# A change to a kernel

A Trainium2 kernel in Tile for eight cores. Each change is traced through the code before it is run; then its result is given, and at the end why.

## The inputs

From the reference program:

~~~python
kernel_name = 'mk_macaron_d2_jaxref_r8_5182d2'
~~~

The reference program's inputs, by name, type and shape, before any split over the cores:

~~~text
L0_attn_hidden_states: bfloat16 [2, 1024, 256]
L0_attn_Wq: bfloat16 [256, 256]
L0_attn_Wk: bfloat16 [256, 256]
L0_attn_Wv: bfloat16 [256, 256]
L0_attn_Wo: bfloat16 [256, 256]
L0_ffn_proj1: bfloat16 [1024, 256]
L0_ffn_proj1_bias: bfloat16 [1024]
L0_ffn_proj2: bfloat16 [256, 1024]
L0_ffn_proj2_bias: bfloat16 [256]
L0_ffn_gate_w: bfloat16 [256, 8]
L1_attn_Wq: bfloat16 [2048, 256]
L1_attn_Wk: bfloat16 [512, 256]
L1_attn_Wv: bfloat16 [512, 256]
L1_attn_Wo: bfloat16 [256, 2048]
L1_attn_bo: bfloat16 [256]
L1_ffn_W1: bfloat16 [6, 1024, 256]
L1_ffn_B1: bfloat16 [6, 1024]
L1_ffn_W2: bfloat16 [6, 256, 1024]
L1_ffn_B2: bfloat16 [6, 256]
L1_ffn_LN_G: bfloat16 [5, 256]
L1_ffn_LN_B: bfloat16 [5, 256]
~~~

## The kernel

This version passes the check below. Parts that the changes do not touch are left out, as marked.

~~~python
import numpy as np
import ml_dtypes
from contextlib import ExitStack
from concourse import mybir, bass
from concourse.masks import make_identity
dt = mybir.dt
AF = mybir.ActivationFunctionType
ALU = mybir.AluOpType
AX = mybir.AxisListType
BF = dt.bfloat16
F32 = dt.float32
EPS = 1e-5
BETA = 0.5
LO, HI = 1e-20, 1e20
def input_shard_spec():
    return {}
def _tables():
    t = np.arange(8)[:, None] + 8 * np.arange(128)[None, :]
    p = np.arange(128)
# ... lines 20 to 52 stand in the diff
            return pp.tile(shape, dtype, name="T", tag="T", bufs=2)
        def W(shape, dtype, tag, bufs=2):
            return wp.tile(shape, dtype, name=tag, tag=tag, bufs=bufs)
# ... lines 56 to 64 stand in the diff
        nc.scalar.dma_start(out=xb[:], in_=Xv[bass.ds(pida, 1)].rearrange("j p b d -> (j p) b d"))
        p1r = ap0.tile([1, 1024], BF, name="p1r")
# ... lines 67 to 93 stand in the diff
        G.memset(nhalf[:], -0.5)
        ones = cp.tile([128, 1], F32, name="ones")
        G.memset(ones[:], 1.0)
        stl = [cp.tile([128, 9], F32, name=f"st{k}") for k in range(4)]
        for k in range(4):
            V.memset(stl[k][:, 6:8], 0.0)
            V.memset(stl[k][:, 8:9], 256.0 * EPS)
        wz = ap0.tile([128, 512], BF, name="wz")
# ... lines 102 to 115 stand in the diff
        nb1 = [cp.tile([128, 256], BF, name=f"nb1_{b}") for b in range(2)]
        def ln_hat(src, nh=None):
            st = stl[cnt[0] % 4]
            cnt[0] += 1
            mv = W([128, 2], F32, "mv", 4)
            rs = W([128, 1], F32, "rs", 4)
            V.bn_stats(out=st[:, 0:6], in_=src)
            V.bn_aggr(out=mv[:], in_=st[:])
            G.tensor_tensor(out=rs[:], in0=mv[:, 1:2], in1=nhalf[:], op=ALU.pow)
            if nh is None:
                nh = W([128, 256], BF, "nh", 4)
            V.tensor_scalar(out=nh[:], in0=src, scalar1=mv[:, 0:1], scalar2=rs[:],
                            op0=ALU.subtract, op1=ALU.mult)
            return nh
        def to_T(nh, dst):
            evac(trans(nh), dst, None)
        def evac(tp, dst=None, off=BETA):
            if dst is None:
                dst = W([128, 2, 128], BF, "nT")[:]
            if off is None:
                V.tensor_copy(out=dst, in_=tp[:])
            else:
                V.tensor_scalar(out=dst, in0=tp[:], scalar1=off, scalar2=None, op0=ALU.add)
            return dst
        def trans(nh):
            tp = TP([128, 2, 128])
# ... lines 142 to 158 stand in the diff
            T.matmul(out=y[:], lhsT=idn[:], rhs=nb, start=True, stop=False)
            for hc in range(6):
                T.matmul(out=y[:], lhsT=hT[:, hc, :], rhs=w2[:, hc, :], start=False, stop=False)
            return y
        def mm2b(y, hT, w2):
            for hc in range(6, 8):
                T.matmul(out=y[:], lhsT=hT[:, hc, :], rhs=w2[:, hc, :], start=False, stop=hc == 7)
# ... lines 166 to 177 stand in the diff
            mm2b(y, hT, w2)
            post(t, y)
        def post_mid(i, nh_out=None, nb_out=None):
            def f(t, y):
                d = st_[t]
# ... lines 183 to 189 stand in the diff
                else:
                    add()
            return f
        def start1(t, src, nh_out=None, nb_out=None):
            d = st_[t]
# ... lines 195 to 201 stand in the diff
            return f
        def then(f, g):
            def h(t, y):
                f(t, y)
                g(t)
# ... lines 207 to 217 stand in the diff
            V.tensor_scalar(out=ok[:], in0=sums, scalar1=LO, scalar2=None, op0=ALU.is_gt)
            V.scalar_tensor_tensor(out=ok[:], in0=sums, scalar=HI, in1=ok[:], op0=ALU.is_lt, op1=ALU.mult)
            okr = W([128, 1], F32, "okr", 1)
            V.tensor_reduce(out=okr[:], in_=ok[:], axis=AX.X, op=ALU.add)
            f = TP([1, 1], F32)
            T.matmul(out=f[:], lhsT=okr[:], rhs=ones[:], start=True, stop=True)
            fi = W([1, 1], dt.int32, "fi", 1)
            V.tensor_copy(out=fi[:], in_=f[:])
            return fi
        def load_flag(fi, n):
            _, (v,) = nc.values_load_multi_w_load_instructions(
                fi[:], min_val=0, max_val=n * 128, skip_runtime_bounds_check_because="a count of n*128 flags")
# ... lines 230 to 240 stand in the diff
            V.tensor_scalar(out=sm, in0=sm, scalar1=mx[:], scalar2=None, op0=ALU.subtract)
            S.activation(out=p, in_=sm, func=AF.Exp, scale=scale)
            for half in range(2):
                tp = TP([128, 4, 128])
                for j in range(4):
                    T.transpose(out=tp[:, j, :], in_=p[:, (half * 4 + j) * 128:(half * 4 + j + 1) * 128],
                                identity=idn[:])
                V.tensor_copy(out=pt[:, half * 4:half * 4 + 4, :], in_=tp[:])
            c = Y([128, nd + 1])
            for kb in range(8):
                T.matmul(out=c[:], lhsT=pt[:, kb, :], rhs=vf[:, kb, :], start=kb == 0, stop=kb == 7)
            rc = W([128, 1], F32, "rcf", 1)
            V.reciprocal(out=rc[:], in_=c[:, nd:nd + 1])
            return c, rc
        def scratch(t0, t1, t2, t3, nd):
            fp = {"sm": t0.bitcast(F32), "kf": t1[:, 0:1024], "mneg": t1[:, 1024:2048],
                  "p": t2[:, 0:1024], "pt": t2[:, 1024:2048].rearrange("p (k f) -> p k f", f=128),
                  "qf": t3[:, 0:128], "cf": t3[:, 128:256],
                  "vf": t3[:, 256:256 + 8 * (nd + 1)].rearrange("p (k f) -> p k f", k=8)}
            V.tensor_scalar(out=fp["mneg"], in0=m01[:], scalar1=1.0, scalar2=3e38,
                            op0=ALU.subtract, op1=ALU.mult)
            return fp
        ap = ap0
        KG = ap.tile([128, 2, 8, 2, 128], BF, name="KG")
        VG = ap.tile([128, 2, 8, 272], BF, name="VG")
        P0 = [ap.tile([128, 16, 128], BF, name=f"P0_{k}") for k in range(8)]
# ... lines 267 to 273 stand in the diff
        wkR = ap.tile([128, 2, 256], BF, name="wkR")
        wqR = ap.tile([128, 2, 256], BF, name="wqR")
        for b in range(2):
            G.memset(va[b][:, :, 16:17], 1.0)
# ... lines 278 to 301 stand in the diff
        sel = ap0.tile([6, 6, 128], BF, name="sel")
        def prep_vec():
            gps = TP([128, 20])
            T.transpose(out=gps[:], in_=vecg[:], identity=idn[:20, :20])
            V.memset(gT[:, :, 0:1], 1.0)
            V.memset(lT[:, :, 0:1], -1.0 / 256.0)
            for k in range(2):
                V.tensor_copy(out=gT[:, k, 1:6], in_=gps[:, k:10:2])
                V.scalar_tensor_tensor(out=lT[:, k, 1:6], in0=gps[:, 10 + k:20:2], scalar=1.0 / BETA,
                                       in1=gT[:, k, 1:6], op0=ALU.mult, op1=ALU.subtract)
            V.tensor_scalar(out=lT[:, :, 1:6], in0=lT[:, :, 1:6], scalar1=1.0 / 256.0, scalar2=None, op0=ALU.mult)
            V.tensor_copy(out=Lm[:], in_=lT[:].rearrange("p k n -> p (k n)").unsqueeze(2).to_broadcast([128, 12, 128]))
            V.tensor_scalar(out=sel[:], in0=idn[0:6, 0:6].unsqueeze(2).to_broadcast([6, 6, 128]),
                            scalar1=1.0 / (256.0 * BETA), scalar2=None, op0=ALU.mult)
        def prep_blk(i):
            for half in range(2):
                sl = slice(half * 512, half * 512 + 512)
                aps = TP([128, 512], F32)
                for k in range(2):
                    T.matmul(out=aps[:], lhsT=Lm[:, 6 * k + i, :], rhs=W1T[i][:, k, sl], start=k == 0, stop=False)
                T.matmul(out=aps[:], lhsT=sel[:, i, :], rhs=b1r[:, sl], start=False, stop=True)
                for k in range(2):
                    V.scalar_tensor_tensor(out=W1T[i][:, k, sl], in0=W1T[i][:, k, sl], scalar=gT[:, k, i:i + 1],
# ... lines 325 to 337 stand in the diff
            V.tensor_tensor(out=t2[:], in0=ps[:, 2:4, :], in1=sinb, op=ALU.mult)
# ... lines 339 to 353 stand in the diff
                for a in range(8):
                    n += cc.remote_dma_broadcast_einops(
# ... lines 356 to 373 stand in the diff
                cc.wait_inc(cc.sems[2 * b + 1], incs[2 * b + 1], acquire=[VG[:, b]])
        table(AF.Exp)
# ... lines 376 to 383 stand in the diff
        nc.sync.dma_start(out=G_b[:], in_=ins["L1_ffn_LN_G"][:, :].partition_broadcast(128))
        LB1 = cp.tile([128, 5, 256], BF, name="LB1")
        nc.sync.dma_start(out=LB1[:], in_=ins["L1_ffn_LN_B"][:, :].partition_broadcast(128))
        for i in range(6):
            W2T.append(wT(ins["L1_ffn_W2"][i], 8, 256, f"W2T{i}"))
        wk1 = wT(ins["L1_attn_Wk"], 2, 512, "wk1")
        wv1 = wT(ins["L1_attn_Wv"], 2, 512, "wv1")
        wq1 = wT(ins["L1_attn_Wq"], 2, 2048, "wq1")
        wo1 = wT(ins["L1_attn_Wo"], 16, 256, "wo1")
        nc.sync.dma_start(out=m01[:], in_=full_d[bass.ds(pids, 1)].rearrange("j p f -> (j p) f"))
        bo_b = cp.tile([128, 256], BF, name="bo_b")
        nc.sync.dma_start(out=bo_b[:], in_=ins["L1_attn_bo"][:].partition_broadcast(128))
        B2_0 = cp.tile([128, 256], BF, name="B2_0")
        xc, xd = xt[1], xt[2]
        def wo0(b):
            cT = W([128, 2, 128], BF, "nT")
            to_T(ctx0[:, b], cT[:])
            y = Y([128, 256])
# ... lines 402 to 431 stand in the diff
            V.reciprocal(out=rc[:], in_=sums0[:, b, :])
            V.tensor_tensor(out=ctx0[:, b].rearrange("p (h e) -> p h e", e=16), in0=Cv[:, :, 0:16],
                            in1=rc[:].unsqueeze(2).to_broadcast([128, 16, 16]), op=ALU.mult)
            if b == 0:
                G.tensor_copy(out=B2_0[:], in_=B2_b[:, 0, :])
                G.tensor_tensor(out=LB1[:], in0=LB1[:], in1=B2_b[:, 1:6, :], op=ALU.add)
            wo0(b)
            start0(b, xc[b])
            if b == 0:
                ready(0)
        fi = flag_branch(sums0[:].rearrange("p b h -> p (b h)"), 32)
        table(AF.Gelu)
        def ffn0_pair(other):
            fin = then(resid(xd, xc), lambda t: start1(t, xd[t], nh1, nb1))
            half_step(0, p1T, p2T, fin, other)
            half_step(1, p1T, p2T, fin)
        ffn0_pair(lambda: ready(1))
        v = load_flag(fi, 32)
        with tc.If(v != 32 * 128, preferred_fallthrough_block=False):
            fp = scratch(*[P0[k][:].rearrange("p h q -> p (h q)") for k in range(4)], 16)
            with tc.For_i(0, 2) as lb:
                with tc.For_i(0, 2) as ld:
# ... lines 454 to 461 stand in the diff
                        V.tensor_scalar(out=ctx0[:, bass.ds(lb, 1), bass.ds((ld * 8 + lh) * 16, 16)]
                                        .rearrange("p b e -> p (b e)"), in0=c[:, 0:16],
                                        scalar1=rcf[:], scalar2=None, op0=ALU.mult)
            for b in range(2):
                wo0(b)
            for b in range(2):
                start0(b, xc[b])
                ready(b)
            ffn0_pair(None)
        es0.close()
        xe, xf = xt[0], xt[1]
        ap = cp
        es1 = ExitStack()
        ap = es1.enter_context(tc.sbuf_pool(name="a1", bufs=1))
        KG = ap.tile([128, 2, 8, 4, 128], BF, name="K1G")
        VG = ap.tile([128, 2, 8, 516], BF, name="V1G")
        RO, RS = [], []
        o = 0
        for kb in range(8):
            RO.append(o)
            RS.append(4 * (128 - 32 * (kb // 2)))
            o += RS[-1]
        NP = 3
        P1 = [ap.tile([128, o], BF, name=f"P1_{k}") for k in range(NP)]
        va = [ap.tile([128, 4, 129], BF, name=f"va1_{b}") for b in range(2)]
        nT2 = ap.tile([128, 2, 2, 128], BF, name="nT2")
        kT = [ap.tile([128, 4, 128], BF, name=f"k1T{b}") for b in range(2)]
        Q1 = ap.tile([128, 4, 2, 128, 4], BF, name="Q1")
        KB = ap.tile([128, 2, 4, 8, 8, 16], BF, name="KB1")
# ... lines 491 to 519 stand in the diff
                incs.append(cc.remote_dma_broadcast_einops(
                    KG[:, b], kT[b][:], remote_sem=cc.sems[2 * b], repeat="R p b f -> S p R b f"))
                n = 0
                for a in range(8):
                    n += cc.remote_dma_broadcast_einops(
                        VG[:, b, a, :], va[b][16 * a:16 * a + 16].rearrange("p h e -> p (h e)"),
                        remote_sem=cc.sems[2 * b + 1], repeat="R r f -> S (R r) f")
                incs.append(n)
            for b in range(2):
                G.memset(va[b][:, :, 128:129], 1.0)
            with tc.manual_schedule(engines=ALL):
                restore()
                ready(0)
                fin = then(resid(xe, xd), lambda t: st_[t].update(nh=ln_hat(xe[t])))
                for i in range(6):
                    pf = post_mid(i) if i < 5 else fin
                    half_step(0, W1T[i], W2T[i], pf, lambda: ready(1))
                    half_step(1, W1T[i], W2T[i], pf,
                              (lambda: ready(0)) if i < 5 else (lambda: to_T(st_[0]["nh"], nT2[:, :, 0, :])))
            kv1(0)
            send1(0)
            to_T(st_[1]["nh"], nT2[:, :, 1, :])
# ... lines 542 to 545 left out
            for k in range(NP):
                for kb in range(1, 8, 2):
                    G.memset(P1[k][:, RO[kb]:RO[kb] + 64], 0.0)
            for b in range(2):
                cc.wait_inc(cc.sems[2 * b], incs[2 * b], acquire=[KG[:, b]])
                cc.wait_inc(cc.sems[2 * b + 1], incs[2 * b + 1], acquire=[VG[:, b]])
        table(AF.Exp)
        def wo1f(b):
            xp = W([128, 256], F32, "xp")
            V.tensor_tensor(out=xp[:], in0=xe[b], in1=bo_b[:], op=ALU.add)
            y = Y([128, 256])
            for h in range(16):
                T.matmul(out=y[:], lhsT=cT1[:, h // 4, b, :, h % 4], rhs=wo1[:, h, :],
                         start=h == 0, stop=h == 15)
            V.tensor_tensor(out=xf[b], in0=y[:], in1=xp[:], op=ALU.add)
        for b in range(2):
            for kv in range(4):
                V.tensor_copy(out=KB[:, b, kv].rearrange("p k R r -> p R k r"),
                              in_=KG[:, b, :, kv, :].rearrange("p R (k r) -> p R k r", r=16))
            for kv in range(4):
                u = b * 4 + kv
# ... lines 567 to 579 stand in the diff
                for mm in range(2):
                    C = Y([128, 2, 129])
                    for mi in range(2):
                        m = mm * 2 + mi
                        for kb in range(2 * m + 2):
                            o = RO[kb] + (m - kb // 2) * 128
                            T.matmul(out=C[:, mi, :], lhsT=P[:, o:o + 128],
                                     rhs=VG[:, b, kb, 129 * kv:129 * kv + 129],
                                     start=kb == 0, stop=kb == 2 * m + 1)
                    V.tensor_copy(out=sums1[:, u, 2 * mm:2 * mm + 2], in_=C[:, :, 128])
                    V.reciprocal(out=rc[:, 2 * mm:2 * mm + 2], in_=sums1[:, u, 2 * mm:2 * mm + 2])
                    V.tensor_tensor(out=ctx[:, 2 * mm:2 * mm + 2, :], in0=C[:, :, 0:128],
                                    in1=rc[:, 2 * mm:2 * mm + 2].unsqueeze(2).to_broadcast([128, 2, 128]),
                                    op=ALU.mult)
                tp = TP([128, 4, 128])
                for m in range(4):
                    T.transpose(out=tp[:, m, :], in_=ctx[:, m, :], identity=idn[:])
                V.tensor_copy(out=cT1[:, kv, b].rearrange("p q g -> p (q g)"),
# ... lines 598 to 600 left out
            if b == 0:
                ready(0)
        fi = flag_branch(sums1[:].rearrange("p b h -> p (b h)"), 32)
        table(AF.Gelu)
        def blk0_pair(other):
            half_step(0, W1T[0], W2T[0], post_mid(0, nh1, nb1), other)
            half_step(1, W1T[0], W2T[0], post_mid(0, nh1, nb1))
        blk0_pair(lambda: ready(1))
        v = load_flag(fi, 32)
        with tc.If(v != 32 * 128, preferred_fallthrough_block=False):
            fp = scratch(*[P1[k][:, 0:2048] for k in range(3)], KG[:, 0].rearrange("p a b c -> p (a b c)"), 128)
            with tc.For_i(0, 2) as lb:
                with tc.For_i(0, 4) as lk:
                    V.tensor_copy(out=fp["kf"], in_=KB[:, bass.ds(lb, 1), bass.ds(lk, 1)]
                                  .rearrange("p b d k R r -> p (b d k R r)"))
                    V.tensor_copy(out=fp["vf"], in_=VG[:, bass.ds(lb, 1), :, bass.ds(lk * 129, 129)]
                                  .rearrange("p b k e -> p (b k) e"))
                    with tc.For_i(0, 4) as lg:
                        V.tensor_copy(out=fp["qf"], in_=Q1[:, bass.ds(lk, 1), bass.ds(lb, 1), :, bass.ds(lg, 1)]
                                      .rearrange("p k b q g -> p (k b q g)"))
                        c, rcf = safe_head(fp, 1.0, 128)
                        V.tensor_scalar(out=fp["cf"], in0=c[:, 0:128], scalar1=rcf[:], scalar2=None, op0=ALU.mult)
                        tp = TP([128, 128])
                        T.transpose(out=tp[:], in_=fp["cf"], identity=idn[:])
                        V.tensor_copy(out=cT1[:, bass.ds(lk, 1), bass.ds(lb, 1), :, bass.ds(lg, 1)]
# ... lines 626 to 628 left out
            for b in range(2):
                start1(b, xf[b])
                ready(b)
# ... lines 632 to 634 left out
        fpool = esf.enter_context(tc.sbuf_pool(name="fin", bufs=1))
# ... lines 636 to 638 left out
        with tc.collective(replica_groups=GRP, shared_outs=[OG[0][:], OG[1][:]], sems=2) as cc:
            with tc.manual_schedule(engines=ALL):
                restore()
                ready(0)
                for i in range(1, 6):
                    pf = post_mid(i) if i < 5 else resid([o_[:] for o_ in ob], xf)
                    half_step(0, W1T[i], W2T[i], pf, lambda: ready(1))
                    half_step(1, W1T[i], W2T[i], pf, (lambda: ready(0)) if i < 5 else None)
            for b in range(2):
                inc = cc.remote_dma_broadcast_einops(OG[b][:], ob[b][:], remote_sem=cc.sems[b],
                                                     repeat="R p f -> S p R f")
# ... lines 650 to 653 left out
~~~

## The check

Each version is built for the chip and then run in the instruction-level simulator with its race detector on. The run must end, and the outputs must be finite and agree with the reference within bounds. A version can fail by a data race, a semaphore race, a deadlock, NaN or inf, wrong values, a read of memory that it has not written, or a refusal by the build. The simulator fills memory that was never written with NaN and refuses most reads of bytes that still belong to an earlier tile. Tile gives a tile its slot at its first write; tiles of one tag take their slots in the order in which the code first writes them, while other ready work may be reordered; a deadlock over slots is found when the kernel is built.

## Change 1, to the kernel above

~~~diff
--- before.py
+++ after.py
@@ -20,33 +20,40 @@
     inv = 1.0 / (10000.0 ** (np.arange(0, 16, 2, dtype=np.float64) / 16.0))
     ang = t[:, None, :] * inv[p % 8][None, :, None]
     sgn = np.where(p % 16 < 8, -1.0, 1.0)[None, :, None]
-    cs = np.stack([np.cos(ang), np.sin(ang) * sgn], axis=2).astype(np.float32)
+    cs = np.concatenate([np.cos(ang), np.sin(ang) * sgn], axis=2).astype(np.float32)
     R, r = p // 16, p % 16
     q = np.arange(16)
     c = np.arange(8)
     m = (8 * r + R)[None, :, None] <= (8 * q[None, None, :] + c[:, None, None])
-    mk = m.astype(ml_dtypes.bfloat16)
+    neg = np.zeros((8, 128, 128), np.float32)
+    for g in range(4):
+        neg[:, 32 * g:32 * g + 16, :] = np.where(m, 0.0, -1e30).transpose(0, 2, 1)
+    eye = np.tile((p[:, None] % 32 == q[None, :]).astype(np.float32), (8, 1, 4))
+    hm = np.concatenate([p[:, None] // 16 == c[None, :], (p[:, None] // 16) % 2 == np.arange(2)[None, :]],
+                        axis=1).astype(np.float32)
     key = (128 * np.arange(8)[:, None, None] + 8 * np.arange(16)[None, None, :]
            + np.arange(8)[None, :, None]).reshape(-1)
     full = (key[None, None, :] <= t[:, :, None]).astype(ml_dtypes.bfloat16)
-    hm = (p[:, None] // 16 == np.arange(8)[None, :]).astype(np.float32)
-    return cs, mk, full, hm
+    f32 = np.concatenate([cs, np.tile(hm, (8, 1, 1))], axis=2)
+    b16 = np.concatenate([m, neg, eye], axis=2).astype(ml_dtypes.bfloat16)
+    tab = np.concatenate([f32.view(np.uint16), b16.view(np.uint16)], axis=2).view(ml_dtypes.bfloat16)
+    return np.ascontiguousarray(tab), full
 def kernel(tc, ins, outs):
     nc = tc.nc
     out = outs[0]
     V, S, G, T = nc.vector, nc.scalar, nc.gpsimd, nc.tensor
-    cs_np, mk_np, full_np, hm_np = _tables()
-    cs_d = nc.inline_tensor(cs_np, name="rope_cs")
-    mk_d = nc.inline_tensor(mk_np, name="diag_mask")
+    tab_np, full_np = _tables()
+    tab_d = nc.inline_tensor(tab_np, name="tables")
     full_d = nc.inline_tensor(full_np, name="full_mask")
-    hm_d = nc.inline_tensor(hm_np, name="head_mask")
     GRP = [list(range(8))]
     with tc.sbuf_pool(name="const", bufs=1) as cp, \
             tc.sbuf_pool(name="work", bufs=2) as wp, \
             tc.psum_pool(name="psum", bufs=1) as pp, \
             tc.manual_schedule(engines={mybir.EngineType.Pool}):
-        def A(shape, dtype=F32):
-            return pp.tile(shape, dtype, name="A", tag="A", bufs=4)
+        def A2():
+            return pp.tile([128, 2, 512], F32, name="A", tag="A", bufs=2)
+        def A2v():
+            return A2()[:].rearrange("p a (c f) -> p (a c) f", f=128)
         def Y(shape, dtype=F32):
             return pp.tile(shape, dtype, name="Y", tag="Y", bufs=2)
         def TP(shape, dtype=BF):
@@ -56,9 +63,9 @@
         es0 = ExitStack()
         ap0 = es0.enter_context(tc.sbuf_pool(name="a0", bufs=1))
         pida = nc.scalar.partition_id()
-        def wT(src, kt, cols, nm, pool=cp):
+        def wT(src, kt, cols, nm, pool=cp, eng=None):
             t_ = pool.tile([128, kt, cols], BF, name=nm)
-            nc.sync.dma_start_transpose(out=t_[:], in_=src[:, :])
+            (eng or nc.sync).dma_start_transpose(out=t_[:], in_=src[:, :])
             return t_
         xb = ap0.tile([128, 2, 256], BF, name="xb")
         Xv = ins["L0_attn_hidden_states"].rearrange("b (p j) d -> j p b d", j=8)
@@ -67,27 +74,27 @@
         nc.scalar.dma_start(out=p1r[:], in_=ins["L0_ffn_proj1_bias"].rearrange("(a p) -> a p", a=1))
         b2p = cp.tile([128, 256], BF, name="b2p")
         nc.scalar.dma_start(out=b2p[:], in_=ins["L0_ffn_proj2_bias"][:].partition_broadcast(128))
-        cs = ap0.tile([128, 2, 128], F32, name="cs")
-        nc.scalar.dma_start(out=cs[:], in_=cs_d[bass.ds(pida, 1)].rearrange("j p a f -> (j p) a f"))
-        mk = cp.tile([128, 16], BF, name="mk")
-        nc.scalar.dma_start(out=mk[:], in_=mk_d[bass.ds(pida, 1)].rearrange("j p f -> (j p) f"))
-        hm = cp.tile([128, 8], F32, name="hm")
-        nc.scalar.dma_start(out=hm[:], in_=hm_d[:, :])
+        tab = cp.tile([128, 740], BF, name="tab")
+        nc.scalar.dma_start(out=tab[:], in_=tab_d[bass.ds(pida, 1)].rearrange("j p f -> (j p) f"))
+        cs = tab[:, 0:512].bitcast(F32).rearrange("p (a f) -> p a f", a=2)
+        hm = tab[:, 512:532].bitcast(F32)
+        mk = tab[:, 532:548]
+        mneg = tab[:, 548:676]
+        eye = tab[:, 676:740].rearrange("p (h q) -> p h q", q=16)
         def table(func):
             tc.keep_in_program_order(S.preload_act_table(func))
         table(AF.Gelu)
         p1T = wT(ins["L0_ffn_proj1"], 2, 1024, "p1T")
         p2T = wT(ins["L0_ffn_proj2"], 8, 256, "p2T")
-        wkT = wT(ins["L0_attn_Wk"], 2, 256, "wkT", ap0)
-        wvT = wT(ins["L0_attn_Wv"], 2, 256, "wvT", ap0)
-        wqT = wT(ins["L0_attn_Wq"], 2, 256, "wqT", ap0)
-        woT = wT(ins["L0_attn_Wo"], 2, 256, "woT", ap0)
+        wkT = wT(ins["L0_attn_Wk"], 2, 256, "wkT", ap0, nc.scalar)
+        wvT = wT(ins["L0_attn_Wv"], 2, 256, "wvT", ap0, nc.scalar)
+        wqT = wT(ins["L0_attn_Wq"], 2, 256, "wqT", ap0, nc.scalar)
         vecg = ap0.tile([20, 128], BF, name="vecg")
         nc.sync.dma_start(out=vecg[0:10], in_=ins["L1_ffn_LN_G"].rearrange("n (a p) -> (n a) p", p=128))
         nc.sync.dma_start(out=vecg[10:20], in_=ins["L1_ffn_LN_B"].rearrange("n (a p) -> (n a) p", p=128))
         b1r = ap0.tile([6, 1024], BF, name="b1r")
         nc.sync.dma_start(out=b1r[:], in_=ins["L1_ffn_B1"][:, :])
-        W1T = [wT(ins["L1_ffn_W1"][0], 2, 1024, "W1T0")]
+        W1T = [wT(ins["L1_ffn_W1"][i], 2, 1024, f"W1T{i}") for i in range(3)]
         idn = cp.tile([128, 128], BF, name="idn")
         make_identity(nc, idn[:])
         nhalf = cp.tile([128, 1], F32, name="nhalf")
@@ -102,14 +109,13 @@
         V.memset(wz[:], 0.0)
         def warm(n, lhsT=None):
             for _ in range(n):
-                T.matmul(out=A([128, 512])[:], lhsT=wz[:, 0:128] if lhsT is None else lhsT, rhs=wz[:],
+                T.matmul(out=A2()[:, 0, :], lhsT=wz[:, 0:128] if lhsT is None else lhsT, rhs=wz[:],
                          start=True, stop=True)
-        warm(14)
-        Lc = ap0.tile([128, 128], BF, name="Lc")
-        V.memset(Lc[:], -1.0 / 256.0)
-        selc = ap0.tile([1, 128], BF, name="selc")
-        V.memset(selc[:], 1.0 / (256.0 * BETA))
+        warm(10)
+        onr = ap0.tile([1, 128], BF, name="onr")
+        V.memset(onr[:], 1.0)
         cnt = [0]
+        POST = []
         x0 = [xb[:, 0, :], xb[:, 1, :]]
         xt = [[cp.tile([128, 256], F32, name=f"x{k}_{b}")[:] for b in range(2)] for k in range(3)]
         nh1 = [cp.tile([128, 256], BF, name=f"nh1_{b}") for b in range(2)]
@@ -142,17 +148,18 @@
             for k in range(2):
                 T.transpose(out=tp[:, k, :], in_=nh[:, k * 128:(k + 1) * 128], identity=idn[:])
             return tp
-        def mm1(nT, w1):
+        def mm1(nT, w1, brow=None):
             hT = W([128, 8, 128], BF, "hT", 3)
-            for half in range(2):
-                ps = A([128, 4, 128])
-                for j in range(4):
-                    hc = half * 4 + j
-                    for k in range(2):
-                        T.matmul(out=ps[:, j, :], lhsT=w1[:, k, hc * 128:(hc + 1) * 128], rhs=nT[:, k, :],
-                                 start=k == 0, stop=k == 1)
-                for j in range(0, 4, 2):
-                    S.activation(out=hT[:, 4 * half + j:4 * half + j + 2, :], in_=ps[:, j:j + 2, :], func=AF.Gelu)
+            ps = A2v()
+            for hc in range(8):
+                for k in range(2):
+                    T.matmul(out=ps[:, hc, :], lhsT=w1[:, k, hc * 128:(hc + 1) * 128], rhs=nT[:, k, :],
+                             start=k == 0, stop=k == 1 and brow is None)
+                if brow is not None:
+                    T.matmul(out=ps[:, hc, :], lhsT=brow[:, hc * 128:(hc + 1) * 128], rhs=onr[:],
+                             start=False, stop=True)
+                if hc % 2 == 1:
+                    S.activation(out=hT[:, hc - 1:hc + 1, :], in_=ps[:, hc - 1:hc + 1, :], func=AF.Gelu)
             return hT
         def mm2a(hT, w2, nb):
             y = Y([128, 256])
@@ -166,12 +173,12 @@
         st_ = [{}, {}]
         def ready(t):
             d = st_[t]
-            d["nT"] = evac(trans(d["nh"]))
+            d["nT"] = evac(trans(d["nh"]), None, d["off"])
             if d.get("nbl") is not None:
                 d.pop("nbl")()
         def half_step(t, w1, w2, post, other=None):
             d = st_[t]
-            hT = mm1(d["nT"], w1)
+            hT = mm1(d["nT"], w1, p1r if w1 is p1T else None)
             y = mm2a(hT, w2, d["nb"])
             if other is not None:
                 other()
@@ -183,7 +190,7 @@
                 nh = ln_hat(y[:], None if nh_out is None else nh_out[t])
                 nb = W([128, 256], BF, "nb", 4) if nb_out is None else nb_out[t]
                 V.tensor_tensor(out=nb[:], in0=nh[:], in1=G_b[:, i, :], op=ALU.mult)
-                d["nh"], d["nb"] = nh, nb[:]
+                d.update(nh=nh, nb=nb[:], off=BETA)
                 add = lambda: V.tensor_tensor(out=nb[:], in0=nb[:], in1=LB1[:, i, :], op=ALU.add)
                 if nb_out is None:
                     d["nbl"] = add
@@ -195,7 +202,7 @@
             nh = ln_hat(src, None if nh_out is None else nh_out[t])
             nb = W([128, 256], BF, "nb", 4) if nb_out is None else nb_out[t]
             V.tensor_tensor(out=nb[:], in0=nh[:], in1=B2_0[:], op=ALU.add)
-            d["nh"], d["nb"] = nh, nb[:]
+            d.update(nh=nh, nb=nb[:], off=BETA)
         def resid(dst, src):
             def f(t, y):
                 V.scalar_tensor_tensor(out=dst[t], in0=y[:], scalar=0.5, in1=src[t], op0=ALU.mult, op1=ALU.add)
@@ -207,11 +214,11 @@
             return h
         def start0(t, src):
             d = st_[t]
-            d["nh"], d["nb"] = ln_hat(src), b2p[:]
+            d.update(nh=ln_hat(src), nb=b2p[:], off=None)
         def restore():
             for t in range(2):
                 st_[t].clear()
-                st_[t].update(nh=nh1[t], nb=nb1[t][:])
+                st_[t].update(nh=nh1[t], nb=nb1[t][:], off=BETA)
         ALL = {mybir.EngineType.PE, mybir.EngineType.Activation, mybir.EngineType.DVE}
         def flag_branch(sums, n):
             ok = W([128, n], F32, "ok", 1)
@@ -230,11 +237,11 @@
             return v
         def safe_head(fp, scale, nd):
             sm, p, pt, qf, kf, vf = (fp[k] for k in ("sm", "p", "pt", "qf", "kf", "vf"))
+            ps = A2()
             for half in range(2):
-                ps = A([128, 512])
                 sl = slice(half * 512, half * 512 + 512)
-                T.matmul(out=ps[:], lhsT=qf, rhs=kf[:, sl], start=True, stop=True)
-                V.tensor_tensor(out=sm[:, sl], in0=ps[:], in1=m01[:, sl], op=ALU.mult)
+                T.matmul(out=ps[:, half, :], lhsT=qf, rhs=kf[:, sl], start=True, stop=True)
+                V.tensor_tensor(out=sm[:, sl], in0=ps[:, half, :], in1=m01[:, sl], op=ALU.mult)
             V.tensor_tensor(out=sm, in0=sm, in1=fp["mneg"], op=ALU.add)
             mx = W([128, 1], F32, "mx", 1)
             V.tensor_reduce(out=mx[:], in_=sm, axis=AX.X, op=ALU.max)
@@ -267,7 +274,7 @@
         va = [ap.tile([128, 16, 17], BF, name=f"va{b}") for b in range(2)]
         kT = [ap.tile([128, 2, 128], BF, name=f"kT{b}") for b in range(2)]
         nTa = [ap.tile([128, 2, 128], BF, name=f"nTa{b}") for b in range(2)]
-        qe = ap.tile([128, 2, 16, 128], BF, name="qe")
+        qe = ap.tile([128, 2, 2, 2, 128], BF, name="qe")
         KB = ap.tile([128, 2, 2, 8, 8, 16], BF, name="KB")
         sums0 = ap.tile([128, 2, 16], F32, name="sums0")
         ctx0 = ap.tile([128, 2, 256], BF, name="ctx0")
@@ -278,24 +285,11 @@
         for kb in range(1, 6):
             G.memset(P0[kb][:, :, 0:16 * kb], 0.0)
         xa = xt[0]
-        for t in range(2):
-            start0(t, x0[t])
-        for half in range(2):
-            sl = slice(half * 512, half * 512 + 512)
-            aps = Y([128, 512])
-            for k in range(2):
-                T.matmul(out=aps[:], lhsT=Lc[:], rhs=p1T[:, k, sl], start=k == 0, stop=False)
-            T.matmul(out=aps[:], lhsT=selc[:], rhs=p1r[:, sl], start=False, stop=True)
-            for k in range(2):
-                V.tensor_tensor(out=p1T[:, k, sl], in0=p1T[:, k, sl], in1=aps[:], op=ALU.add)
-        ready(0)
-        half_step(0, p1T, p2T, resid(xa, x0), lambda: ready(1))
-        half_step(1, p1T, p2T, resid(xa, x0))
         for dst, src in ((wkR, wkT), (wqR, wqT)):
             d4 = dst[:].rearrange("p k (h t e) -> p (k h) t e", t=2, e=8)
             s4 = src[:].rearrange("p k (h t e) -> p (k h) t e", t=2, e=8)
             for tw in range(2):
-                G.tensor_copy(out=d4[:, :, tw, :], in_=s4[:, :, 1 - tw, :])
+                POST.append((d4[:, :, tw, :], s4[:, :, 1 - tw, :]))
         gT = cp.tile([128, 2, 6], F32, name="gT")
         lT = cp.tile([128, 2, 6], F32, name="lT")
         Lm = ap0.tile([128, 12, 128], BF, name="Lm")
@@ -325,13 +319,13 @@
                                            in1=aps[:], op0=ALU.mult, op1=ALU.add)
         cosb = cs[:, 0, :].unsqueeze(1).to_broadcast([128, 2, 128])
         sinb = cs[:, 1, :].unsqueeze(1).to_broadcast([128, 2, 128])
-        def rope_proj(w, wr, nT, dst):
-            ps = A([128, 4, 128])
+        def rope_mm(w, wr, nT, ps):
             for i, ww in enumerate((w, wr)):
                 for d in range(2):
                     for k in range(2):
                         T.matmul(out=ps[:, i * 2 + d, :], lhsT=ww[:, k, d * 128:(d + 1) * 128],
                                  rhs=nT[:, k, :], start=k == 0, stop=k == 1)
+        def rope_dve(ps, dst):
             t1 = W([128, 2, 128], F32, "rt1")
             t2 = W([128, 2, 128], F32, "rt2")
             V.tensor_tensor(out=t1[:], in0=ps[:, 0:2, :], in1=cosb, op=ALU.mult)
@@ -339,15 +333,7 @@
             V.tensor_tensor(out=dst, in0=t1[:], in1=t2[:], op=ALU.add)
         with tc.collective(replica_groups=GRP, shared_outs=[KG[:], VG[:]], sems=4) as cc:
             incs = []
-            for b in range(2):
-                nh = ln_hat(xa[b])
-                to_T(nh, nTa[b][:])
-                rope_proj(wkT, wkR, nTa[b], kT[b][:])
-                ps = Y([128, 256])
-                for k in range(2):
-                    T.matmul(out=ps[:], lhsT=nTa[b][:, k, :], rhs=wvT[:, k, :], start=k == 0, stop=k == 1)
-                S.copy(out=va[b][:, :, 0:16], in_=ps[:].rearrange("p (h e) -> p h e", e=16))
-            for b in range(2):
+            def send0(b):
                 incs.append(cc.remote_dma_broadcast_einops(
                     KG[:, b], kT[b][:], remote_sem=cc.sems[2 * b], repeat="R p b f -> S p R b f"))
                 n = 0
@@ -356,18 +342,44 @@
                         VG[:, b, a, :], va[b][16 * a:16 * a + 16].rearrange("p h e -> p (h e)"),
                         remote_sem=cc.sems[2 * b + 1], repeat="R r f -> S (R r) f")
                 incs.append(n)
+            def kv0(b):
+                to_T(st_[b]["nh"], nTa[b][:])
+                ps = A2v()
+                rope_mm(wkT, wkR, nTa[b], ps)
+                pv = ps[:, 4:6, :].rearrange("p a f -> p (a f)")
+                for k in range(2):
+                    T.matmul(out=pv, lhsT=nTa[b][:, k, :], rhs=wvT[:, k, :], start=k == 0, stop=k == 1)
+                S.copy(out=va[b][:, :, 0:16], in_=pv.rearrange("p (h e) -> p h e", e=16))
+                rope_dve(ps, kT[b][:])
+            def q0(b):
+                ps = A2v()
+                rope_mm(wqT, wqR, nTa[b], ps)
+                q_ = W([128, 2, 128], BF, "q")
+                rope_dve(ps, q_[:])
+                for v_ in range(2):
+                    V.tensor_scalar(out=qe[:, b, :, v_, :], in0=q_[:], scalar1=hm[:, 8 + v_:9 + v_], scalar2=None,
+                                    op0=ALU.mult)
+            with tc.manual_schedule(engines=ALL):
+                for t in range(2):
+                    start0(t, x0[t])
+                for o_, i_ in POST:
+                    G.tensor_copy(out=o_, in_=i_)
+                ready(0)
+                fin = then(resid(xa, x0), lambda t: st_[t].update(nh=ln_hat(xa[t])))
+                half_step(0, p1T, p2T, fin, lambda: ready(1))
+                h1 = mm1(st_[1]["nT"], p1T, p1r)
+                prep_vec()
+                kv0(0)
+                send0(0)
+                y = mm2a(h1, p2T, b2p[:])
+                mm2b(y, h1, p2T)
+                fin(1, y)
+                kv0(1)
+                send0(1)
+                for b in range(2):
+                    q0(b)
             for kb in range(6, 8):
                 G.memset(P0[kb][:, :, 0:16 * kb], 0.0)
-            for b in range(2):
-                q_ = W([128, 2, 128], BF, "q")
-                rope_proj(wqT, wqR, nTa[b], q_[:])
-                for h in range(8):
-                    dst = qe[:, b].rearrange("p (d h) q -> p d h q", d=2)[:, :, h, :]
-                    if h % 2 == 0:
-                        V.tensor_scalar(out=dst, in0=q_[:], scalar1=hm[:, h:h + 1], scalar2=None, op0=ALU.mult)
-                    else:
-                        S.activation(out=dst, in_=q_[:], func=AF.Identity, scale=hm[:, h:h + 1])
-            prep_vec()
             prep_blk(0)
             for b in range(2):
                 cc.wait_inc(cc.sems[2 * b], incs[2 * b], acquire=[KG[:, b]])
@@ -376,8 +388,9 @@
         m01 = cp.tile([128, 1024], BF, name="m01")
         pids = nc.sync.partition_id()
         W2T = []
-        for i in range(1, 6):
+        for i in range(3, 6):
             W1T.append(wT(ins["L1_ffn_W1"][i], 2, 1024, f"W1T{i}"))
+        woT = wT(ins["L0_attn_Wo"], 2, 256, "woT", ap0)
         B2_b = ap0.tile([128, 6, 256], BF, name="B2_b")
         nc.sync.dma_start(out=B2_b[:], in_=ins["L1_ffn_B2"][:, :].partition_broadcast(128))
         G_b = cp.tile([128, 5, 256], BF, name="G_b")
@@ -402,30 +415,45 @@
             for k in range(2):
                 T.matmul(out=y[:], lhsT=cT[:, k, :], rhs=woT[:, k, :], start=k == 0, stop=k == 1)
             V.tensor_tensor(out=xc[b], in0=y[:], in1=xa[b], op=ALU.add)
-        PREP = {(0, 3): 1, (0, 6): 2, (1, 0): 3, (1, 2): 4, (1, 4): 5}
+        PREP = {(0, 0): 1, (0, 1): 2, (0, 2): 3, (0, 4): 4, (1, 0): 5}
+        KGRP = ((0,), (1,), (2,), (3,), (4, 5), (6, 7))
         for b in range(2):
             for d in range(2):
                 V.tensor_copy(out=KB[:, b, d].rearrange("p k R r -> p R k r"),
                               in_=KG[:, b, :, d, :].rearrange("p R (k r) -> p R k r", r=16))
             C = Y([128, 272])
-            for kb in range(8):
-                if (b, kb) in PREP:
+            for kbs in KGRP:
+                if (b, kbs[0]) in PREP:
                     with tc.high_priority(offset=-400):
-                        prep_blk(PREP[(b, kb)])
-                n = 128 - 16 * kb
-                hu = 4 if kb < 4 else 8
-                for u in range(16 // hu):
-                    ps = A([128, hu, n])
-                    T.matmul(out=ps[:], lhsT=KB[:, b, (u * hu) // 8, kb].rearrange("p R r -> p (R r)"),
-                             rhs=qe[:, b, u * hu:(u + 1) * hu, 16 * kb:128], start=True, stop=True)
-                    S.activation(out=P0[kb][:, u * hu:(u + 1) * hu, 16 * kb:128], in_=ps[:],
-                                 func=AF.Exp, scale=0.25)
-                dg = P0[kb][:, :, 16 * kb:16 * kb + 16]
-                V.tensor_tensor(out=dg, in0=dg, in1=mk[:].unsqueeze(1).to_broadcast([128, 16, 16]), op=ALU.mult)
-                for h in range(16):
-                    T.matmul(out=C[:, 17 * h:17 * h + 17], lhsT=P0[kb][:, h, :],
-                             rhs=VG[:, b, kb, 17 * h:17 * h + 17],
-                             start=(kb == 0 and h == 0), stop=(kb == 7 and h == 15))
+                        prep_blk(PREP[(b, kbs[0])])
+                pa = [A2(), A2()]
+                off = 0
+                for kb in kbs:
+                    n = 128 - 16 * kb
+                    for d in range(2):
+                        for g in range(4):
+                            rows = slice(32 * g, 32 * g + 32)
+                            T.matmul(out=pa[g // 2][:, g % 2, off + 2 * d * n:off + 2 * d * n + 2 * n],
+                                     lhsT=KB[rows, b, d, kb].rearrange("p R r -> p (R r)"),
+                                     rhs=qe[rows, b, d, :, 16 * kb:128], start=d == 0 and off == 0, stop=False,
+                                     skip_group_check=True)
+                    for g in range(4):
+                        rows = slice(32 * g, 32 * g + 32)
+                        o_ = pa[g // 2][:, g % 2, off:off + 4 * n].rearrange("p (h q) -> p h q", q=n)[:, :, 0:16]
+                        T.matmul(out=o_, lhsT=mneg[rows, :], rhs=eye[rows], start=False, stop=True,
+                                 skip_group_check=True)
+                    for i in range(2):
+                        S.activation(out=P0[kb][:, 8 * i:8 * i + 8, 16 * kb:128]
+                                     .rearrange("p (g h) q -> p g h q", g=2),
+                                     in_=pa[i][:, :, off:off + 4 * n].rearrange("p g (h q) -> p g h q", q=n),
+                                     func=AF.Exp, scale=0.25)
+                    off += 4 * n
+                for kb in kbs:
+                    for h in range(16):
+                        hp = (h % 8) // 2 * 4 + h // 8 * 2 + h % 2
+                        T.matmul(out=C[:, 17 * h:17 * h + 17], lhsT=P0[kb][:, hp, :],
+                                 rhs=VG[:, b, kb, 17 * h:17 * h + 17],
+                                 start=(kb == 0 and h == 0), stop=(kb == 7 and h == 15))
             Cv = C[:].rearrange("p (h e) -> p h e", e=17)
             V.tensor_copy(out=sums0[:, b, :], in_=Cv[:, :, 16])
             rc = W([128, 16], F32, "rc")
@@ -454,8 +482,11 @@
                     V.tensor_copy(out=fp["kf"], in_=KB[:, bass.ds(lb, 1), bass.ds(ld, 1)]
                                   .rearrange("p b d k R r -> p (b d k R r)"))
                     with tc.For_i(0, 8) as lh:
-                        V.tensor_copy(out=fp["qf"], in_=qe[:, bass.ds(lb, 1), bass.ds(ld * 8 + lh, 1), :]
-                                      .rearrange("p b h q -> p (b h q)"))
+                        qv = [qe[:, bass.ds(lb, 1), bass.ds(ld, 1), v_, :].rearrange("p b d q -> p (b d q)")
+                              for v_ in range(2)]
+                        V.tensor_tensor(out=fp["qf"], in0=qv[0], in1=qv[1], op=ALU.add)
+                        V.tensor_tensor(out=fp["qf"], in0=fp["qf"],
+                                        in1=hm[:, bass.ds(lh, 1)].to_broadcast([128, 128]), op=ALU.mult)
                         V.tensor_copy(out=fp["vf"], in_=VG[:, bass.ds(lb, 1), :, bass.ds((ld * 8 + lh) * 17, 17)]
                                       .rearrange("p b k e -> p (b k) e"))
                         c, rcf = safe_head(fp, 0.25, 16)
@@ -491,29 +522,29 @@
         sums1 = ap.tile([128, 8, 4], F32, name="sums1")
         cT1 = ap.tile([128, 4, 2, 128, 4], BF, name="cT1")
         def kv1(b):
-            ps = A([128, 4, 128])
+            ps = A2v()
             for j in range(4):
                 for k in range(2):
                     T.matmul(out=ps[:, j, :], lhsT=wk1[:, k, j * 128:(j + 1) * 128], rhs=nT2[:, k, b, :],
                              start=k == 0, stop=k == 1)
-            V.tensor_copy(out=kT[b][:], in_=ps[:])
-            ps = A([128, 4, 128])
+            V.tensor_copy(out=kT[b][:], in_=ps[:, 0:4, :])
+            pv = ps[:, 4:8, :].rearrange("p a f -> p (a f)")
             for k in range(2):
-                T.matmul(out=ps[:], lhsT=nT2[:, k, b, :], rhs=wv1[:, k, :], start=k == 0, stop=k == 1)
-            S.copy(out=va[b][:, :, 0:128], in_=ps[:])
+                T.matmul(out=pv, lhsT=nT2[:, k, b, :], rhs=wv1[:, k, :], start=k == 0, stop=k == 1)
+            S.copy(out=va[b][:, :, 0:128], in_=ps[:, 4:8, :])
         def q1(b):
-            for kv in range(4):
-                ps = A([128, 4, 128])
-                for g in range(4):
-                    h = kv * 4 + g
+            for kp in range(2):
+                ps = A2v()
+                for h in range(8):
                     for k in range(2):
-                        T.matmul(out=ps[:, g, :], lhsT=wq1[:, k, h * 128:(h + 1) * 128], rhs=nT2[:, k, b, :],
-                                 start=k == 0, stop=k == 1)
-                dst = Q1[:, kv, b].rearrange("p q g -> p g q")
-                if kv % 2 == 0:
-                    S.copy(out=dst, in_=ps[:])
-                else:
-                    V.tensor_copy(out=dst, in_=ps[:])
+                        T.matmul(out=ps[:, h, :], lhsT=wq1[:, k, (kp * 8 + h) * 128:(kp * 8 + h + 1) * 128],
+                                 rhs=nT2[:, k, b, :], start=k == 0, stop=k == 1)
+                for i in range(2):
+                    dst = Q1[:, 2 * kp + i, b].rearrange("p q g -> p g q")
+                    if i == 0:
+                        S.copy(out=dst, in_=ps[:, 0:4, :])
+                    else:
+                        V.tensor_copy(out=dst, in_=ps[:, 4:8, :])
         with tc.collective(replica_groups=GRP, shared_outs=[KG[:], VG[:]], sems=4) as cc:
             incs = []
             def send1(b):
@@ -567,13 +598,15 @@
                 P = P1[u % NP]
                 for kb in range(8):
                     n = 4 * (128 - 16 * kb)
-                    ps = A([128, n])
-                    T.matmul(out=ps[:], lhsT=KB[:, b, kv, kb].rearrange("p R r -> p (R r)"),
+                    if kb % 2 == 0:
+                        pa = A2()
+                    ps = pa[:, kb % 2, 0:n]
+                    T.matmul(out=ps, lhsT=KB[:, b, kv, kb].rearrange("p R r -> p (R r)"),
                              rhs=Q1[:, kv, b, 16 * kb:128, :], start=True, stop=True)
                     o = RO[kb] + 64 * (kb % 2)
-                    S.activation(out=P[:, o:o + n], in_=ps[:], func=AF.Exp)
+                    S.activation(out=P[:, o:o + n], in_=ps, func=AF.Exp)
                     dg = P[:, o:o + 64].rearrange("p (q g) -> p q g", g=4)
-                    V.tensor_tensor(out=dg, in0=dg, in1=mk[:].unsqueeze(2).to_broadcast([128, 16, 4]),
+                    V.tensor_tensor(out=dg, in0=dg, in1=mk.unsqueeze(2).to_broadcast([128, 16, 4]),
                                     op=ALU.mult)
                 ctx = W([128, 4, 128], BF, "ctx1")
                 rc = W([128, 4], F32, "rc1")
~~~

### Trace

1. The hunks in order.
- `_tables` packs cos/sin, head masks, `m`, `neg` and `eye` into one `tab`.
- PSUM tag "A" goes from four tiles to `A2`, two tiles of [128, 2, 512] F32.
- `wT` gains `eng`; wk, wv and wq transposes move to the scalar queue; `W1T` 0 to 2 load early; `woT` loads late.
- `cs`, `hm`, `mk`, `mneg`, `eye` become views of `tab`.
- The weight folding of `p1T` goes; `mm1` takes `brow`; `d["off"]` is new.
- `safe_head` uses one `A2`.
- `qe` shrinks to [128, 2, 2, 2, 128].
- The layer-0 first half-step, K/V, sends and Q move into one manual schedule.
- Layer-0 scores use 32-row matmuls with an additive mask.
- The fallback rebuilds `qf`; `kv1`, `q1` and the layer-1 scores use `A2`.

2. Table widths. `ang` is (8,128,128), so `cs` is (8,128,256). `hm` is 8+2 columns. `f32` has 266 columns, or 532 half-words. `b16` has 16+128+64 = 208. The total is 740, which equals the tile. The slices 0:512, 512:532, 532:548, 548:676 and 676:740 match. F32 views start at bytes 0 and 1024, both multiples of 4. One DMA writes all of it before any view is read.

3. Is a raw half-word a hazard? Low halves of F32 values read as bf16 can look like NaN. The DMA has equal dtypes and moves bytes; every engine reads those columns through `.bitcast(F32)`, where they are finite. The Trainium skill does not say what a simulator does with such patterns in a copy, so a small doubt stays here.

4. PSUM space: `A2` takes 2×2 banks, "Y" two, "T" two: eight. Each matmul stays in one bank: in `A2v` indices 0–3 are bank 0 and 4–7 bank 1; `pv = ps[:, 4:6, :]` lies in bank 1.

5. `mm1` with the bias. For hc=0: k=0 start, k=1 no stop, then `lhsT=brow[...]` [1,128] and `rhs=onr[:]` [1,128] accumulate bias per hidden row. hc=1 starts again and clears the bank's bits, but hc=0 is complete and its data stay. hc=7 ends the same way. The activation of hc 0–1 and the matmul of hc 2 share bank 0; Tile serializes same-bank pairs of two engines within a tensor. Queue order carries PE against PE.

6. Is the arithmetic kept? Formerly the input was nh+0.5 and the weights had −colsum/256 + bias/(256·0.5) added, giving nh·w + bias. Now `start0` sets `off=None`, `evac` copies plainly, and the raw `p1r` is added. In `ffn0_pair` the first half-step again follows `start0` with `w1 is p1T`, so it matches. `start1`, `post_mid` and `restore` set `off=BETA`. Every printed `ready` therefore finds a key.

7. The first manual block, in order. Pool: two pow, four POST copies, pow of `fin(0)`, `send0(0)`, pow of `fin(1)`, `send0(1)`. `send0(0)` needs `kT[0]` and `va[0]`, which come from `kv0(0)`, whose inputs are `xa[0]`'s nh and `wkR`; all lie earlier on every queue. `h1` waits between: "hT" has three slots, "Y" has two, and `y` is opened only after `kv0(0)`. `A2` slots go mm1(0), h1, kv0(0), kv0(1), q0(0), q0(1); from kv0(0) on, each waits for a reader that precedes it in every program order. "nh" has four slots and four first uses. No backward edge exists, so no cycle. The ones in `va[b][:, :, 16:17]` are written by a Pool memset ahead of the sends. `prep_vec` is defined above this block and its inputs are loaded earlier.

8. Two transpose streams now exist, SP and ACT. The Trainium skill's DMA page warns that transposes from both queues in flight together silently corrupt. Does anything hold them apart? Tile serializes transposing DMAs on different streams, and transposes against remote sends. The order p1T, p2T, then ACT's three, then `W1T` is acyclic.

9. Scores, kbs=(0,), n=128. g=0..3 write `pa[g // 2][:, g % 2]`: four distinct banks. Row tiles of one tiling mode may not write one bank and quadrant at one time, and here each g has its own bank; the mask matmul for g uses the same rows and the same bank. d=0 starts at columns 0:256; d=1 has start False at 256:512, whose bits are clear, so it overwrites. The mask then adds on q 0:16 of each of four heads, where bits are set.

10. The middle and last groups. (4,5): n=64 takes 256 columns; kb=5 has off=256, n=48, 192 columns, ending at 448. Start is False there, but kb=4's start cleared the whole bank, so it overwrites. ACT reading kb=4 against PE writing kb=5 is the same-bank case Tile serializes. (6,7): 128+64=192. The next group's `A2` slots wait on both activations, which wait on all row tiles.

11. Mask value: out[m, h, q] sums `mneg[p, m]` over rows with p%32 == q, that is `neg[32g+q, m]`, 0 or −1e30, transposed from `m`. exp(0.25·−1e30) is 0, as the old multiplication gave. `eye` and `mneg` rows 16–31 of each group contribute zero.

12. Head order. Row group g holds heads 2g and 2g+1 of half d; `qe` keeps parity v by `hm[:, 8 + v_]`. The bank column order is 2d+v, and `P0` index is 8i + 4(g%2) + 2d+v = 4g+2d+v. The reader's `hp` for h=11: (3//2)·4 + 2 + 1 = 7; head 11 is d=1, g=1, v=1: 4+2+1 = 7. For h=0: 0; for h=15: 12+2+1 = 15. Zero columns 0:16·kb remain from the Pool memsets, and apply to all heads.

13. Activation patterns: in [128,2,4,n] with steps 512, n, 1; out steps 512, 128, 1. Both are partition plus three dims. Operands start at partitions 0, 32, 64, 96, the legal row positions.

14. `PREP` keys (0,0),(0,1),(0,2),(0,4),(1,0) are all group heads in `KGRP`, so blocks 1–5 are each prepared once; block 0 is called in the collective. `W1T` is filled 0–2 then 3–5, in index order. `woT` is loaded before `wo0` is called.

15. Fallback: qe over v sums to q; times `hm[:, lh]` selects the head. Layer 1: `pa` serves kb pairs, n=512 at most per bank; `q1` writes kv=2kp+i from heads kp·8..kp·8+7, matching. `mk.unsqueeze` works on the view. SBUF falls by about 6 KiB for `qe`, while `tab` adds under 1 KiB.

16. Weighing. No hunk yields a fault. The riskiest new access is the row-tiled accumulation with start False at off>0; `start=d == 0 and off == 0` per g, with `pa[g // 2][:, g % 2, ...]`, closes it. The remaining doubts are the NaN-looking half-words in the table copy and unseen builder checks. The forecast is a pass.

Verdict before the run: it passes the check (chance of passing: 77 in 100).

### Result

The version produced NaN or inf.

~~~text
concourse.bass_interp.WorkerFailure: Worker process crashed during simulation: 1 (exit code 1), 2 (exit code 1), 3 (exit code 1), 4 (exit code 1), 5 (exit code 1), 6 (exit code 1), 7 (exit code 1), 8 (exit code 1)
Worker 1 raised bass_rust.NonfiniteError: tables has 144 nan elements, 0.15202702702702703%
(The other workers' errors are in this exception's `raised`, and on stderr.)
~~~

## Trying a fix

Step 3 raised this doubt. Worker 1's message counts 144 NaN among 128·740 = 94720 elements of `tables`: low halves of F32 `cs` values read as bf16. `.view(ml_dtypes.bfloat16)` set it off. The copy needs an F32 type on both sides; bf16 pairs stay finite because their high half is finite.

~~~diff
--- before.py
+++ after.py
@@ -37,6 +37,6 @@
     f32 = np.concatenate([cs, np.tile(hm, (8, 1, 1))], axis=2)
     b16 = np.concatenate([m, neg, eye], axis=2).astype(ml_dtypes.bfloat16)
-    tab = np.concatenate([f32.view(np.uint16), b16.view(np.uint16)], axis=2).view(ml_dtypes.bfloat16)
-    return np.ascontiguousarray(tab), full
+    tab = np.concatenate([f32.view(np.uint16), b16.view(np.uint16)], axis=2)
+    return np.ascontiguousarray(tab).view(np.float32), full
 def kernel(tc, ins, outs):
     nc = tc.nc
@@ -76,5 +76,5 @@
         nc.scalar.dma_start(out=b2p[:], in_=ins["L0_ffn_proj2_bias"][:].partition_broadcast(128))
         tab = cp.tile([128, 740], BF, name="tab")
-        nc.scalar.dma_start(out=tab[:], in_=tab_d[bass.ds(pida, 1)].rearrange("j p f -> (j p) f"))
+        nc.scalar.dma_start(out=tab[:].bitcast(F32), in_=tab_d[bass.ds(pida, 1)].rearrange("j p f -> (j p) f"))
         cs = tab[:, 0:512].bitcast(F32).rearrange("p (a f) -> p a f", a=2)
         hm = tab[:, 512:532].bitcast(F32)
~~~

Both sides of the copy become 370 F32 columns, the same 1480 bytes per partition, so every later view keeps its offset. The F32 values are finite, and pairs of `m`, `neg` and `eye` read as F32 have a finite exponent, at worst subnormal. Space and queues are unchanged. The crash came early, so the row-tiled scores and the new schedule remain unproved and could hide a second fault. Chance of passing: 80 in 100.

The patched version passed the check.

The run confirms that the copy passes once both sides are F32, and shows no second fault (the patched version was not run on a chip). The two hunks were run together, so neither is proven alone. The patch only quiets the check: the same 1480 bytes reach each partition of `tab`, and every later view is unchanged. It gives up nothing of the change and adds no order.

## Why change 1 failed

The rule is read from the message and the passing run: a DMA copy that reads elements that are NaN in the dtype of the access is refused. Before the change `cs_np` was a float32 tensor of its own, so its halves were not read as bf16.

On a chip the failing version should be unharmed (not run): an equal-dtype DMA moves bytes and every engine reads them as finite F32, so only the checker objects.

The trace in hindsight. Step 3 found the place and let it go: "Low halves of F32 values read as bf16 can look like NaN." It then argued from the engines' reads through `.bitcast(F32)` and left "a small doubt". That argument bears on the chip; what was assumed is that the simulator judges a value only where an engine computes with it. The stated check fails a version for NaN or inf, and the DMA source `tab_d` is itself a bf16 tensor in the failing version.

The printed code allowed the count that was skipped. A low half is NaN in bf16 where bits 14 to 7 are all ones and the seven below are not all zero: 254 patterns in 65,536. With 128 × 256 low halves per core, uniform bits would give about 127 NaNs. Since `inv[p % 8]` repeats each value on 16 partitions, these are 2,048 separate values with about 8 expected NaNs among them (144 is 16 × 9), so some were nearly certain.

Step 16, "No hunk yields a fault", is therefore false for this check. Step 2's widths and slices are right, but it tested alignment and size, not the values. Steps 9, 10 and 12, on the scores and the head order, hold, and the patched version keeps those lines.

To carry over. When a change packs float32 data into a tensor declared bf16, count the half-words that decode as NaN in bf16, since this simulator refuses them even in a byte copy. Storing the pack as float32 and copying it through an F32 view of the tile passed here.
